# A change to a kernel

A Trainium2 kernel in raw Bass. Each change is traced through the code before it is run; then its result is given, and at the end why.

## The inputs

From the reference program:

~~~python
kernel_name = 'mk_dlrm_tower_d1_rec_r8_9b0e6f'
~~~

The reference program's inputs, by name, type and shape:

~~~text
dense_ctx: float32 [512, 16]
ids: int32 [512, 32]
tbl_0: float32 [1000, 64]
tbl_1: float32 [1000, 64]
tbl_2: float32 [125000, 64]
tbl_3: float32 [12500, 64]
tbl_4: float32 [12500, 64]
tbl_5: float32 [125000, 64]
tbl_6: float32 [1250, 64]
tbl_7: float32 [12500, 64]
tbl_8: float32 [125000, 64]
tbl_9: float32 [1000, 64]
tbl_10: float32 [1000, 64]
tbl_11: float32 [1250, 64]
tbl_12: float32 [1000, 64]
tbl_13: float32 [12500, 64]
tbl_14: float32 [1250, 64]
tbl_15: float32 [1000, 64]
tbl_16: float32 [1250, 64]
tbl_17: float32 [12500, 64]
tbl_18: float32 [1000, 64]
tbl_19: float32 [1000, 64]
tbl_20: float32 [1000, 64]
tbl_21: float32 [12500, 64]
tbl_22: float32 [1000, 64]
tbl_23: float32 [1250, 64]
tbl_24: float32 [12500, 64]
tbl_25: float32 [1250, 64]
tbl_26: float32 [1000, 64]
tbl_27: float32 [12500, 64]
tbl_28: float32 [1000, 64]
tbl_29: float32 [1000, 64]
tbl_30: float32 [1250, 64]
tbl_31: float32 [1250, 64]
W_top1: float32 [512, 512]
b_top1: float32 [512]
W_top2: float32 [512, 256]
b_top2: float32 [256]
W_top3: float32 [256, 1]
L0_rec_W: float32 [496, 64, 64]
~~~

## The kernel

This version passes the check below.

~~~python
import concourse.bass as bass
from concourse import mybir
from contextlib import ExitStack
FP32 = mybir.dt.float32
FP32R = mybir.dt.float32r
INT32 = mybir.dt.int32
ALU = mybir.AluOpType
ACT = mybir.ActivationFunctionType
BATCH, TABLES, DIM, DENSE = 512, 32, 64, 16
PAIRS = TABLES // 2
HIDDEN1, HIDDEN2 = 512, 256
P = 128
BTILES = BATCH // P
ZTILES = 4
COLGROUPS = 4
UNITS_PER_ZTILE = 64
INTERACTIONS = TABLES * (TABLES - 1) // 2
UNITS = PAIRS * PAIRS
UNIT = 2 * DIM
CHUNK = 8 * UNIT
def weight_row(i, j):
    return i * (2 * TABLES - i - 1) // 2 + (j - i - 1)
def blocks():
    out, unit = [], 0
    for b in range(PAIRS):
        for a in range(b + 1):
            out.append((a, b, unit))
            unit += 1 if a == b else 2
    assert unit == UNITS == ZTILES * UNITS_PER_ZTILE
    return out
def z_place(unit):
    q, v = divmod(unit, UNITS_PER_ZTILE)
    return q, v % COLGROUPS, v // COLGROUPS
def layout():
    import numpy as np
    weights = np.full(UNITS * 2, -1)
    rows = np.zeros((ZTILES, P), np.int64)
    place = np.zeros((DENSE, ZTILES, P), np.float32)
    for a, b, unit in blocks():
        for s in range(1 if a == b else 2):
            q, cg, pos = z_place(unit + s)
            for h in range(2):
                row = 32 * cg + 2 * pos + h
                if a == b and h == 0:
                    rows[q, row] = INTERACTIONS + a
                    place[a, q, row] = 1.0
                else:
                    rows[q, row] = weight_row(2 * a + s, 2 * b + h)
                    weights[2 * (unit + s) + h] = rows[q, row]
    return weights, rows, place.reshape(DENSE, ZTILES * P)
def tower(nc, t, out):
    work = blocks()
    NB = len(work)
    CHUNKS = UNITS * UNIT // CHUNK
    NE, NS, NR, NW, NM = 4, 2, 3, 5, 4
    PARTS = 3
    done_with = [max(k for k, (_, _, unit) in enumerate(work) if unit * UNIT // CHUNK <= c) for c in range(CHUNKS)]
    ends = [k for k, (a, b, unit) in enumerate(work) if unit % UNITS_PER_ZTILE + (1 if a == b else 2) >= UNITS_PER_ZTILE]
    first = [b * (b + 1) // 2 for b in range(PAIRS)]
    after = [first[b] - 1 - (4 if b >= 7 else 0) for b in range(PAIRS)]
    def due(k):
        return [b for b in range(PAIRS) if after[b] == k]
    def chunks_due(k):
        return [c for c in range(CHUNKS) if (done_with[c - NW] if c >= NW else -1) == k]
    with ExitStack() as ctx:
        def sb(name, shape, dt=FP32):
            return ctx.enter_context(nc.sbuf_tensor(name, shape, dt))
        def sem(name):
            return ctx.enter_context(nc.semaphore(name))
        ids = sb("ids", [P, BTILES, TABLES], INT32)
        emb = sb("emb", [P, NE, BTILES, P])
        embS = sb("embS", [P, NS, BTILES * 2, 2, DIM], FP32R)
        embT = sb("embT", [P, PAIRS, BATCH])
        embHL = sb("embHL", [P, TABLES, BATCH], FP32R)
        w = sb("w", [P, NR, CHUNK])
        wH = sb("wH", [P, NW, CHUNK], FP32R)
        wL = sb("wL", [P, NW, CHUNK], FP32R)
        prod = sb("prod", [P, NM, 2, BATCH])
        ident = sb("ident", [P, P])
        sel = sb("sel", [P, 16, 32])
        place = sb("place", [DENSE, ZTILES * P])
        denseT = sb("denseT", [DENSE, BATCH])
        zT = sb("zT", [P, ZTILES, BATCH])
        w1 = sb("w1", [P, ZTILES, HIDDEN1])
        w2 = sb("w2", [P, HIDDEN1 // P, HIDDEN2])
        w3 = sb("w3", [P, HIDDEN2 // P])
        b1 = sb("b1", [P, HIDDEN1 // P])
        b2 = sb("b2", [P, HIDDEN2 // P])
        h1 = embT[:, 0:HIDDEN1 // P, :]
        h2 = embT[:, HIDDEN1 // P:(HIDDEN1 + HIDDEN2) // P, :]
        y = embT[0:1, (HIDDEN1 + HIDDEN2) // P, :]
        ps = ctx.enter_context(nc.psum_tensor("ps", [P, 8, BATCH], FP32))
        LEFT, TR, Z = [0, 2], [4, 5], [6, 7]
        ids_in = sem("ids_in")
        dense_in = sem("dense_in")
        top_in = sem("top_in")
        emb_in = [sem(f"emb_in{n}") for n in range(NE)]
        w_in = [sem(f"w_in{n}") for n in range(NR)]
        ident_set = sem("ident_set")
        sel_set = sem("sel_set")
        wH_ready = sem("wH_ready")
        wL_ready = sem("wL_ready")
        embH_ready = sem("embH_ready")
        embL_ready = sem("embL_ready")
        transposed = sem("transposed")
        embT_ready = sem("embT_ready")
        left_ready = sem("left_ready")
        prod_ready = sem("prod_ready")
        summed = sem("summed")
        zT_ready = sem("zT_ready")
        h1_done = sem("h1_done")
        h1_ready = sem("h1_ready")
        h2_done = sem("h2_done")
        h2_ready = sem("h2_ready")
        y_done = sem("y_done")
        y_ready = sem("y_ready")
        stored = sem("stored")
        block = ctx.enter_context(nc.Block())
        @block.sync
        def _(sp):
            sp.dma_start(ids[:, :, :], t["ids"]).then_inc(ids_in, 16)
            for c in range(CHUNKS):
                if c >= NR:
                    sp.wait_ge(wL_ready, c - NR + 1)
                for s in range(2):
                    sp.dma_start(w[s * DIM:(s + 1) * DIM, c % NR, :],
                                 t["L0_rec_W"][:, c * CHUNK:(c + 1) * CHUNK]).then_inc(w_in[c % NR], 16)
                if c == 0:
                    sp.dma_start(denseT[:, :], t["dense_ctx"]).then_inc(dense_in, 16)
                    sp.dma_start(place[:, :], t["place"]).then_inc(dense_in, 16)
                if c == NW:
                    sp.dma_start(w1[:, :, :], t["W_top1"]).then_inc(top_in, 16)
                    sp.dma_start(w2[:, :, :], t["W_top2"]).then_inc(top_in, 16)
                    sp.dma_start(w3[:, :], t["W_top3"]).then_inc(top_in, 16)
                    sp.dma_start(b1[:, :], t["b_top1"]).then_inc(top_in, 16)
                    sp.dma_start(b2[:, :], t["b_top2"]).then_inc(top_in, 16)
            sp.wait_ge(y_ready, 1)
            sp.dma_start(out, y).then_inc(stored, 16)
            sp.wait_ge(stored, 16)
        @block.gpsimd
        def _(pool):
            nc.gpsimd.memset(ident[:, :], 0.0).then_inc(ident_set, 1)
            pool.wait_ge(ident_set, 1)
            nc.gpsimd.affine_select(out=ident[:, :], in_=ident[:, :], compare_op=ALU.not_equal, fill=1.0, base=0,
                                    pattern=[[-1, P]], channel_multiplier=1).then_inc(ident_set, 1)
            pool.wait_ge(ids_in, 16)
            for b in range(PAIRS):
                if b >= NE:
                    pool.wait_ge(embL_ready, b - NE + 1)
                    pool.wait_ge(transposed, PARTS * (b - NE) + 1)
                for f in (2 * b, 2 * b + 1):
                    for n in range(BTILES):
                        nc.gpsimd.indirect_dma_start(
                            out=emb[:, b % NE, n, (f % 2) * DIM:(f % 2 + 1) * DIM], out_offset=None,
                            in_=t[f"tbl_{f}"],
                            in_offset=bass.IndirectOffsetOnAxis(ap=ids[:, n, f:f + 1], axis=0),
                        ).then_inc(emb_in[b % NE], 16)
        @block.tensor
        def _(pe):
            def transpose_pair(b):
                for p in range(PARTS):
                    x = PARTS * b + p
                    if x >= 2:
                        pe.wait_ge(embT_ready, x - 1)
                    if p == 0:
                        pe.wait_ge(emb_in[b % NE], 16 * 2 * BTILES * (b // NE + 1))
                    if p == 1:
                        pe.wait_ge(embL_ready, b + 1)
                    for n in range(BTILES):
                        if p == 0:
                            src = emb[:, b % NE, n, :]
                        else:
                            src = embS[:, b % NS, 2 * n + p - 1, :, :].rearrange("p h d -> p (h d)").bitcast(FP32)
                        last = nc.tensor.transpose(ps[:, TR[x % 2], n * P:(n + 1) * P], src, ident[:, :])
                    last.then_inc(transposed, 1)
            def left(k):
                a, b, unit = work[k]
                pe.wait_ge(embT_ready, PARTS * (b + 1))
                if k >= 2:
                    pe.wait_ge(prod_ready, k - 1)
                for s in range(1 if a == b else 2):
                    c, at = divmod((unit + s) * UNIT, CHUNK)
                    pe.wait_ge(wL_ready, c + 1)
                    for n, part in enumerate((wH, wL)):
                        last = nc.tensor.matmul(ps[:, LEFT[k % 2] + s, :], part[:, c % NW, at:at + UNIT],
                                                embHL[:, 2 * a + s, :], start=n == 0, stop=n == 1)
                last.then_inc(left_ready, 1)
            opened = set()
            def total(k):
                a, b, unit = work[k]
                pe.wait_ge(prod_ready, k + 1)
                for s in range(1 if a == b else 2):
                    q, cg, pos = z_place(unit + s)
                    if q not in opened:
                        opened.add(q)
                        if q >= 2:
                            pe.wait_ge(zT_ready, q - 1)
                        nc.tensor.matmul(ps[:, Z[q % 2], :], place[:, q * P:(q + 1) * P], denseT[:, :],
                                         start=True, stop=False, skip_group_check=True)
                    r = slice(DIM, P) if a == b else slice(0, P)
                    last = nc.tensor.matmul(ps[32 * cg:32 * cg + 32, Z[q % 2], :], sel[r, pos, :],
                                            prod[r, k % NM, s, :], start=False, stop=pos == 15, skip_group_check=True)
                last.then_inc(summed, 1)
            pe.wait_ge(ident_set, 2)
            pe.wait_ge(sel_set, 3)
            pe.wait_ge(dense_in, 32)
            transpose_pair(0)
            for m in range(0, NB + 2, 2):
                for k in range(m, min(m + 2, NB)):
                    left(k)
                    for b in due(k):
                        transpose_pair(b)
                for k in range(max(m - 2, 0), m):
                    total(k)
            pe.wait_ge(top_in, 80)
            pe.wait_ge(zT_ready, ZTILES)
            for m in range(HIDDEN1 // P):
                for q in range(ZTILES):
                    last = nc.tensor.matmul(ps[:, m, :], w1[:, q, m * P:(m + 1) * P], zT[:, q, :],
                                            start=q == 0, stop=q == ZTILES - 1)
                last.then_inc(h1_done, 1)
            for m in range(HIDDEN2 // P):
                for q in range(HIDDEN1 // P):
                    pe.wait_ge(h1_ready, q + 1)
                    last = nc.tensor.matmul(ps[:, 4 + m, :], w2[:, q, m * P:(m + 1) * P], h1[:, q, :],
                                            start=q == 0, stop=q == HIDDEN1 // P - 1)
                last.then_inc(h2_done, 1)
            for q in range(HIDDEN2 // P):
                pe.wait_ge(h2_ready, q + 1)
                last = nc.tensor.matmul(ps[0:1, 6, :], w3[:, q:q + 1], h2[:, q, :],
                                        start=q == 0, stop=q == HIDDEN2 // P - 1)
            last.then_inc(y_done, 1)
        @block.vector
        def _(dve):
            def weights_lo(c):
                dve.wait_ge(wH_ready, c + 1)
                if c >= NW:
                    dve.wait_ge(left_ready, done_with[c - NW] + 1)
                nc.vector.tensor_tensor(wL[:, c % NW, :], w[:, c % NR, :], wH[:, c % NW, :].bitcast(FP32),
                                        ALU.subtract).then_inc(wL_ready, 1)
            def pair_lo(b):
                dve.wait_ge(embH_ready, b + 1)
                nc.vector.tensor_tensor(embS[:, b % NS, :, 1, :],
                                        emb[:, b % NE, :, :].rearrange("p n (f d) -> p (n f) d", f=2),
                                        embS[:, b % NS, :, 0, :].bitcast(FP32), ALU.subtract).then_inc(embL_ready, 1)
            nc.vector.memset(sel[:, :, :], 0.0).then_inc(sel_set, 1)
            dve.wait_ge(sel_set, 1)
            flat = sel[:, :, :].rearrange("p a c -> p (a c)")
            nc.vector.memset(flat[0:DIM, 0:511:34], 1.0).then_inc(sel_set, 1)
            nc.vector.memset(flat[DIM:P, 1:512:34], 1.0).then_inc(sel_set, 1)
            for c in chunks_due(-1):
                weights_lo(c)
            pair_lo(0)
            for k, (a, b, unit) in enumerate(work):
                dve.wait_ge(left_ready, k + 1)
                if k >= NM:
                    dve.wait_ge(summed, k - NM + 1)
                bank = LEFT[k % 2]
                if a == b:
                    nc.vector.tensor_tensor(prod[DIM:P, k % NM, 0, :], ps[DIM:P, bank, :], embT[DIM:P, b, :],
                                            ALU.mult).then_inc(prod_ready, 1)
                else:
                    nc.vector.tensor_tensor(prod[:, k % NM, :, :], ps[:, bank:bank + 2, :],
                                            embT[:, b:b + 1, :].broadcast_to([P, 2, BATCH]),
                                            ALU.mult).then_inc(prod_ready, 1)
                for n in due(k):
                    pair_lo(n)
                for c in chunks_due(k):
                    weights_lo(c)
            dve.wait_ge(y_done, 1)
            nc.vector.tensor_copy(y, ps[0:1, 6, :]).then_inc(y_ready, 1)
        @block.scalar
        def _(act):
            def weights_hi(c):
                act.wait_ge(w_in[c % NR], 32 * (c // NR + 1))
                if c >= NW:
                    act.wait_ge(left_ready, done_with[c - NW] + 1)
                nc.scalar.copy(wH[:, c % NW, :], w[:, c % NR, :]).then_inc(wH_ready, 1)
            def pair_hi(b):
                act.wait_ge(emb_in[b % NE], 16 * 2 * BTILES * (b // NE + 1))
                if b >= NS:
                    act.wait_ge(transposed, PARTS * (b - NS + 1))
                nc.scalar.copy(embS[:, b % NS, :, 0, :],
                               emb[:, b % NE, :, :].rearrange("p n (f d) -> p (n f) d", f=2)).then_inc(embH_ready, 1)
            def pair_out(b):
                for p in range(PARTS):
                    act.wait_ge(transposed, PARTS * b + p + 1)
                    dst = embT[:, b, :] if p == 0 else embHL[:, 2 * b + p - 1, :]
                    nc.scalar.copy(dst, ps[:, TR[(PARTS * b + p) % 2], :]).then_inc(embT_ready, 1)
            def z_out(q):
                act.wait_ge(summed, ends[q] + 1)
                nc.scalar.copy(zT[:, q, :], ps[:, Z[q % 2], :]).then_inc(zT_ready, 1)
            for c in chunks_due(-1):
                weights_hi(c)
            pair_hi(0)
            pair_out(0)
            for k in range(NB):
                for b in due(k):
                    pair_hi(b)
                    pair_out(b)
                for c in chunks_due(k):
                    weights_hi(c)
                if k - 4 in ends:
                    z_out(ends.index(k - 4))
            z_out(ZTILES - 1)
            act.wait_ge(top_in, 80)
            for m in range(HIDDEN1 // P):
                act.wait_ge(h1_done, m + 1)
                nc.scalar.activation(h1[:, m, :], ps[:, m, :], ACT.Relu, bias=b1[:, m:m + 1]).then_inc(h1_ready, 1)
            for m in range(HIDDEN2 // P):
                act.wait_ge(h2_done, m + 1)
                nc.scalar.activation(h2[:, m, :], ps[:, 4 + m, :], ACT.Relu, bias=b2[:, m:m + 1]).then_inc(h2_ready, 1)
def kernel(**inputs):
    import numpy as np
    import concourse.bacc as bacc
    from concourse.bass_utils import run_bass_kernel_spmd
    def tiled(a):
        a = a.reshape(-1, P, a.shape[-1])
        return a.transpose(1, 0, 2)
    nc = bacc.Bacc("TRN2", target_bir_lowering=False, num_devices=1)
    weights, rows, place = layout()
    x = {name: np.asarray(a) for name, a in inputs.items()}
    arrays = {f"tbl_{f}": x[f"tbl_{f}"] for f in range(TABLES)}
    arrays["ids"] = tiled(x["ids"])
    arrays["dense_ctx"] = x["dense_ctx"].T
    w = np.zeros((DIM, 2 * UNITS, DIM), x["L0_rec_W"].dtype)
    w[:, weights >= 0] = x["L0_rec_W"][weights[weights >= 0]].transpose(1, 0, 2)
    arrays["L0_rec_W"] = w.reshape(DIM, UNITS * UNIT)
    arrays["W_top1"] = tiled(x["W_top1"][rows.reshape(-1)])
    arrays["W_top2"] = tiled(x["W_top2"])
    arrays["W_top3"] = x["W_top3"].reshape(-1, P).T
    arrays["b_top1"] = x["b_top1"].reshape(-1, P).T
    arrays["b_top2"] = x["b_top2"].reshape(-1, P).T
    arrays["place"] = place
    arrays = {name: np.ascontiguousarray(a) for name, a in arrays.items()}
    t = {name: nc.dram_tensor(f"in_{name}", a.shape, mybir.dt.from_np(a.dtype), kind="ExternalInput").ap()
         for name, a in arrays.items()}
    out = nc.dram_tensor("out_y", (1, BATCH), FP32, kind="ExternalOutput").ap()
    tower(nc, t, out)
    r = run_bass_kernel_spmd(nc, [{f"in_{name}": a for name, a in arrays.items()}], core_ids=[0])
    return r.results[0]["out_y"].reshape(BATCH, 1)
~~~

## The check

Each version is built for the chip and then run in the instruction-level simulator with its race detector on. The run must end, and the outputs must be finite and agree with the reference within bounds. A version can fail by a data race, a semaphore race, a deadlock, NaN or inf, wrong values, a read of memory that it has not written, or a refusal by the build. The simulator fills memory that was never written with NaN and refuses most reads of bytes that still belong to an earlier tile.

## Change 1, to the kernel above

~~~diff
--- before.py
+++ after.py
@@ -23,7 +23,7 @@
 def blocks():
     out, unit = [], 0
     for b in range(PAIRS):
-        for a in range(b + 1):
+        for a in ([b] + list(range(b)) if b % 2 else range(b + 1)):
             out.append((a, b, unit))
             unit += 1 if a == b else 2
     assert unit == UNITS == ZTILES * UNITS_PER_ZTILE
@@ -52,14 +52,19 @@
     work = blocks()
     NB = len(work)
     CHUNKS = UNITS * UNIT // CHUNK
-    NE, NS, NR, NW, NM = 4, 2, 3, 5, 4
-    PARTS = 3
+    NE, NR, NW, NL, NM = 4, 3, 6, 3, 4
+    LAG = 4
     done_with = [max(k for k, (_, _, unit) in enumerate(work) if unit * UNIT // CHUNK <= c) for c in range(CHUNKS)]
-    ends = [k for k, (a, b, unit) in enumerate(work) if unit % UNITS_PER_ZTILE + (1 if a == b else 2) >= UNITS_PER_ZTILE]
-    first = [b * (b + 1) // 2 for b in range(PAIRS)]
-    after = [first[b] - 1 - (4 if b >= 7 else 0) for b in range(PAIRS)]
+    ends = [k for k, (a, b, unit) in enumerate(work) if (unit + (1 if a == b else 2)) % UNITS_PER_ZTILE == 0]
+    after = [b * (b + 1) // 2 - 1 - (4 if b >= 7 else 0) for b in range(PAIRS)]
+    DVE_CHUNKS = NW
+    split_after = [min(PAIRS - 1, work[done_with[c - NW]][1] + 2) if c >= DVE_CHUNKS else None for c in range(CHUNKS)]
+    early = [ends[ZTILES - 2] + LAG + 6 + 4 * m for m in range(HIDDEN1 // P)]
     def due(k):
         return [b for b in range(PAIRS) if after[b] == k]
+    def sums_due(k):
+        last = NB if k == NB - 1 else k - LAG + 2
+        return range(max(0, k - LAG), last) if k % 2 else range(0)
     def chunks_due(k):
         return [c for c in range(CHUNKS) if (done_with[c - NW] if c >= NW else -1) == k]
     with ExitStack() as ctx:
@@ -69,7 +74,6 @@
             return ctx.enter_context(nc.semaphore(name))
         ids = sb("ids", [P, BTILES, TABLES], INT32)
         emb = sb("emb", [P, NE, BTILES, P])
-        embS = sb("embS", [P, NS, BTILES * 2, 2, DIM], FP32R)
         embT = sb("embT", [P, PAIRS, BATCH])
         embHL = sb("embHL", [P, TABLES, BATCH], FP32R)
         w = sb("w", [P, NR, CHUNK])
@@ -89,8 +93,9 @@
         h1 = embT[:, 0:HIDDEN1 // P, :]
         h2 = embT[:, HIDDEN1 // P:(HIDDEN1 + HIDDEN2) // P, :]
         y = embT[0:1, (HIDDEN1 + HIDDEN2) // P, :]
+        h1_part = emb[:, :, :, :].rearrange("p s n c -> p s (n c)")
         ps = ctx.enter_context(nc.psum_tensor("ps", [P, 8, BATCH], FP32))
-        LEFT, TR, Z = [0, 2], [4, 5], [6, 7]
+        LEFT, TR, Z = [0, 2, 4], 6, 7
         ids_in = sem("ids_in")
         dense_in = sem("dense_in")
         top_in = sem("top_in")
@@ -99,16 +104,19 @@
         ident_set = sem("ident_set")
         sel_set = sem("sel_set")
         wH_ready = sem("wH_ready")
-        wL_ready = sem("wL_ready")
-        embH_ready = sem("embH_ready")
-        embL_ready = sem("embL_ready")
+        wL_dve = sem("wL_dve")
+        wL_pool = sem("wL_pool")
         transposed = sem("transposed")
         embT_ready = sem("embT_ready")
+        embLo_ready = sem("embLo_ready")
         left_ready = sem("left_ready")
         prod_ready = sem("prod_ready")
         summed = sem("summed")
         zT_ready = sem("zT_ready")
+        part_done = sem("part_done")
+        part_ready = sem("part_ready")
         h1_done = sem("h1_done")
+        h1_added = sem("h1_added")
         h1_ready = sem("h1_ready")
         h2_done = sem("h2_done")
         h2_ready = sem("h2_ready")
@@ -116,12 +124,17 @@
         y_ready = sem("y_ready")
         stored = sem("stored")
         block = ctx.enter_context(nc.Block())
+        def wait_split(eng, c):
+            if c < DVE_CHUNKS:
+                eng.wait_ge(wL_dve, c + 1)
+            else:
+                eng.wait_ge(wL_pool, c - DVE_CHUNKS + 1)
         @block.sync
         def _(sp):
             sp.dma_start(ids[:, :, :], t["ids"]).then_inc(ids_in, 16)
             for c in range(CHUNKS):
                 if c >= NR:
-                    sp.wait_ge(wL_ready, c - NR + 1)
+                    wait_split(sp, c - NR)
                 for s in range(2):
                     sp.dma_start(w[s * DIM:(s + 1) * DIM, c % NR, :],
                                  t["L0_rec_W"][:, c * CHUNK:(c + 1) * CHUNK]).then_inc(w_in[c % NR], 16)
@@ -146,8 +159,7 @@
             pool.wait_ge(ids_in, 16)
             for b in range(PAIRS):
                 if b >= NE:
-                    pool.wait_ge(embL_ready, b - NE + 1)
-                    pool.wait_ge(transposed, PARTS * (b - NE) + 1)
+                    pool.wait_ge(transposed, b - NE + 1)
                 for f in (2 * b, 2 * b + 1):
                     for n in range(BTILES):
                         nc.gpsimd.indirect_dma_start(
@@ -155,34 +167,31 @@
                             in_=t[f"tbl_{f}"],
                             in_offset=bass.IndirectOffsetOnAxis(ap=ids[:, n, f:f + 1], axis=0),
                         ).then_inc(emb_in[b % NE], 16)
+                for c in range(CHUNKS):
+                    if split_after[c] == b:
+                        pool.wait_ge(wH_ready, c + 1)
+                        pool.wait_ge(left_ready, done_with[c - NW] + 1)
+                        nc.gpsimd.tensor_tensor(wL[:, c % NW, :], w[:, c % NR, :], wH[:, c % NW, :].bitcast(FP32),
+                                                ALU.subtract).then_inc(wL_pool, 1)
         @block.tensor
         def _(pe):
             def transpose_pair(b):
-                for p in range(PARTS):
-                    x = PARTS * b + p
-                    if x >= 2:
-                        pe.wait_ge(embT_ready, x - 1)
-                    if p == 0:
-                        pe.wait_ge(emb_in[b % NE], 16 * 2 * BTILES * (b // NE + 1))
-                    if p == 1:
-                        pe.wait_ge(embL_ready, b + 1)
-                    for n in range(BTILES):
-                        if p == 0:
-                            src = emb[:, b % NE, n, :]
-                        else:
-                            src = embS[:, b % NS, 2 * n + p - 1, :, :].rearrange("p h d -> p (h d)").bitcast(FP32)
-                        last = nc.tensor.transpose(ps[:, TR[x % 2], n * P:(n + 1) * P], src, ident[:, :])
-                    last.then_inc(transposed, 1)
+                pe.wait_ge(emb_in[b % NE], 16 * 2 * BTILES * (b // NE + 1))
+                if b >= 1:
+                    pe.wait_ge(embLo_ready, 2 * b)
+                for n in range(BTILES):
+                    last = nc.tensor.transpose(ps[:, TR, n * P:(n + 1) * P], emb[:, b % NE, n, :], ident[:, :])
+                last.then_inc(transposed, 1)
             def left(k):
                 a, b, unit = work[k]
-                pe.wait_ge(embT_ready, PARTS * (b + 1))
-                if k >= 2:
-                    pe.wait_ge(prod_ready, k - 1)
+                pe.wait_ge(embLo_ready, 2 * ((a if a < b else b) + 1))
+                if k >= NL:
+                    pe.wait_ge(prod_ready, k - NL + 1)
                 for s in range(1 if a == b else 2):
                     c, at = divmod((unit + s) * UNIT, CHUNK)
-                    pe.wait_ge(wL_ready, c + 1)
+                    wait_split(pe, c)
                     for n, part in enumerate((wH, wL)):
-                        last = nc.tensor.matmul(ps[:, LEFT[k % 2] + s, :], part[:, c % NW, at:at + UNIT],
+                        last = nc.tensor.matmul(ps[:, LEFT[k % NL] + s, :], part[:, c % NW, at:at + UNIT],
                                                 embHL[:, 2 * a + s, :], start=n == 0, stop=n == 1)
                 last.then_inc(left_ready, 1)
             opened = set()
@@ -193,38 +202,47 @@
                     q, cg, pos = z_place(unit + s)
                     if q not in opened:
                         opened.add(q)
-                        if q >= 2:
-                            pe.wait_ge(zT_ready, q - 1)
-                        nc.tensor.matmul(ps[:, Z[q % 2], :], place[:, q * P:(q + 1) * P], denseT[:, :],
+                        if q >= 1:
+                            pe.wait_ge(zT_ready, q)
+                        nc.tensor.matmul(ps[:, Z, :], place[:, q * P:(q + 1) * P], denseT[:, :],
                                          start=True, stop=False, skip_group_check=True)
                     r = slice(DIM, P) if a == b else slice(0, P)
-                    last = nc.tensor.matmul(ps[32 * cg:32 * cg + 32, Z[q % 2], :], sel[r, pos, :],
+                    last = nc.tensor.matmul(ps[32 * cg:32 * cg + 32, Z, :], sel[r, pos, :],
                                             prod[r, k % NM, s, :], start=False, stop=pos == 15, skip_group_check=True)
                 last.then_inc(summed, 1)
             pe.wait_ge(ident_set, 2)
             pe.wait_ge(sel_set, 3)
             pe.wait_ge(dense_in, 32)
             transpose_pair(0)
-            for m in range(0, NB + 2, 2):
-                for k in range(m, min(m + 2, NB)):
-                    left(k)
-                    for b in due(k):
-                        transpose_pair(b)
-                for k in range(max(m - 2, 0), m):
-                    total(k)
-            pe.wait_ge(top_in, 80)
+            for k in range(NB):
+                left(k)
+                for b in due(k):
+                    transpose_pair(b)
+                if k in early:
+                    m = early.index(k)
+                    if m == 0:
+                        pe.wait_ge(top_in, 80)
+                        pe.wait_ge(zT_ready, ZTILES - 1)
+                        pe.wait_ge(embLo_ready, TABLES)
+                    else:
+                        pe.wait_ge(part_ready, m)
+                    for q in range(ZTILES - 1):
+                        last = nc.tensor.matmul(ps[:, TR, :], w1[:, q, m * P:(m + 1) * P], zT[:, q, :],
+                                                start=q == 0, stop=q == ZTILES - 2)
+                    last.then_inc(part_done, 1)
+                for m in sums_due(k):
+                    total(m)
             pe.wait_ge(zT_ready, ZTILES)
             for m in range(HIDDEN1 // P):
-                for q in range(ZTILES):
-                    last = nc.tensor.matmul(ps[:, m, :], w1[:, q, m * P:(m + 1) * P], zT[:, q, :],
-                                            start=q == 0, stop=q == ZTILES - 1)
-                last.then_inc(h1_done, 1)
-            for m in range(HIDDEN2 // P):
-                for q in range(HIDDEN1 // P):
-                    pe.wait_ge(h1_ready, q + 1)
+                nc.tensor.matmul(ps[:, m, :], w1[:, ZTILES - 1, m * P:(m + 1) * P], zT[:, ZTILES - 1, :],
+                                 start=True, stop=True).then_inc(h1_done, 1)
+            for q in range(HIDDEN1 // P):
+                pe.wait_ge(h1_ready, q + 1)
+                for m in range(HIDDEN2 // P):
                     last = nc.tensor.matmul(ps[:, 4 + m, :], w2[:, q, m * P:(m + 1) * P], h1[:, q, :],
                                             start=q == 0, stop=q == HIDDEN1 // P - 1)
-                last.then_inc(h2_done, 1)
+                    if q == HIDDEN1 // P - 1:
+                        last.then_inc(h2_done, 1)
             for q in range(HIDDEN2 // P):
                 pe.wait_ge(h2_ready, q + 1)
                 last = nc.tensor.matmul(ps[0:1, 6, :], w3[:, q:q + 1], h2[:, q, :],
@@ -232,30 +250,28 @@
             last.then_inc(y_done, 1)
         @block.vector
         def _(dve):
-            def weights_lo(c):
-                dve.wait_ge(wH_ready, c + 1)
-                if c >= NW:
-                    dve.wait_ge(left_ready, done_with[c - NW] + 1)
-                nc.vector.tensor_tensor(wL[:, c % NW, :], w[:, c % NR, :], wH[:, c % NW, :].bitcast(FP32),
-                                        ALU.subtract).then_inc(wL_ready, 1)
             def pair_lo(b):
-                dve.wait_ge(embH_ready, b + 1)
-                nc.vector.tensor_tensor(embS[:, b % NS, :, 1, :],
-                                        emb[:, b % NE, :, :].rearrange("p n (f d) -> p (n f) d", f=2),
-                                        embS[:, b % NS, :, 0, :].bitcast(FP32), ALU.subtract).then_inc(embL_ready, 1)
+                dve.wait_ge(embT_ready, 3 * (b + 1))
+                for h in range(2):
+                    here, there = slice(h * DIM, (h + 1) * DIM), slice((1 - h) * DIM, (2 - h) * DIM)
+                    nc.vector.tensor_tensor(embHL[there, 2 * b + h, :], ps[here, TR, :],
+                                            embHL[here, 2 * b + h, :].bitcast(FP32),
+                                            ALU.subtract).then_inc(embLo_ready, 1)
             nc.vector.memset(sel[:, :, :], 0.0).then_inc(sel_set, 1)
             dve.wait_ge(sel_set, 1)
             flat = sel[:, :, :].rearrange("p a c -> p (a c)")
             nc.vector.memset(flat[0:DIM, 0:511:34], 1.0).then_inc(sel_set, 1)
             nc.vector.memset(flat[DIM:P, 1:512:34], 1.0).then_inc(sel_set, 1)
-            for c in chunks_due(-1):
-                weights_lo(c)
+            for c in range(DVE_CHUNKS):
+                dve.wait_ge(wH_ready, c + 1)
+                nc.vector.tensor_tensor(wL[:, c, :], w[:, c % NR, :], wH[:, c, :].bitcast(FP32),
+                                        ALU.subtract).then_inc(wL_dve, 1)
             pair_lo(0)
             for k, (a, b, unit) in enumerate(work):
                 dve.wait_ge(left_ready, k + 1)
                 if k >= NM:
                     dve.wait_ge(summed, k - NM + 1)
-                bank = LEFT[k % 2]
+                bank = LEFT[k % NL]
                 if a == b:
                     nc.vector.tensor_tensor(prod[DIM:P, k % NM, 0, :], ps[DIM:P, bank, :], embT[DIM:P, b, :],
                                             ALU.mult).then_inc(prod_ready, 1)
@@ -265,8 +281,11 @@
                                             ALU.mult).then_inc(prod_ready, 1)
                 for n in due(k):
                     pair_lo(n)
-                for c in chunks_due(k):
-                    weights_lo(c)
+            for m in range(HIDDEN1 // P):
+                dve.wait_ge(h1_done, m + 1)
+                if m == 0:
+                    dve.wait_ge(part_ready, HIDDEN1 // P)
+                nc.vector.tensor_tensor(h1_part[:, m, :], ps[:, m, :], h1_part[:, m, :], ALU.add).then_inc(h1_added, 1)
             dve.wait_ge(y_done, 1)
             nc.vector.tensor_copy(y, ps[0:1, 6, :]).then_inc(y_ready, 1)
         @block.scalar
@@ -276,37 +295,37 @@
                 if c >= NW:
                     act.wait_ge(left_ready, done_with[c - NW] + 1)
                 nc.scalar.copy(wH[:, c % NW, :], w[:, c % NR, :]).then_inc(wH_ready, 1)
-            def pair_hi(b):
-                act.wait_ge(emb_in[b % NE], 16 * 2 * BTILES * (b // NE + 1))
-                if b >= NS:
-                    act.wait_ge(transposed, PARTS * (b - NS + 1))
-                nc.scalar.copy(embS[:, b % NS, :, 0, :],
-                               emb[:, b % NE, :, :].rearrange("p n (f d) -> p (n f) d", f=2)).then_inc(embH_ready, 1)
             def pair_out(b):
-                for p in range(PARTS):
-                    act.wait_ge(transposed, PARTS * b + p + 1)
-                    dst = embT[:, b, :] if p == 0 else embHL[:, 2 * b + p - 1, :]
-                    nc.scalar.copy(dst, ps[:, TR[(PARTS * b + p) % 2], :]).then_inc(embT_ready, 1)
+                act.wait_ge(transposed, b + 1)
+                for h in range(2):
+                    here = slice(h * DIM, (h + 1) * DIM)
+                    nc.scalar.copy(embHL[here, 2 * b + h, :], ps[here, TR, :]).then_inc(embT_ready, 1)
+                nc.scalar.copy(embT[:, b, :], ps[:, TR, :]).then_inc(embT_ready, 1)
             def z_out(q):
                 act.wait_ge(summed, ends[q] + 1)
-                nc.scalar.copy(zT[:, q, :], ps[:, Z[q % 2], :]).then_inc(zT_ready, 1)
+                nc.scalar.copy(zT[:, q, :], ps[:, Z, :]).then_inc(zT_ready, 1)
             for c in chunks_due(-1):
                 weights_hi(c)
-            pair_hi(0)
             pair_out(0)
             for k in range(NB):
                 for b in due(k):
-                    pair_hi(b)
                     pair_out(b)
                 for c in chunks_due(k):
                     weights_hi(c)
-                if k - 4 in ends:
-                    z_out(ends.index(k - 4))
+                if k in early:
+                    m = early.index(k)
+                    if m == 0:
+                        act.wait_ge(top_in, 80)
+                    act.wait_ge(part_done, m + 1)
+                    nc.scalar.activation(h1_part[:, m, :], ps[:, TR, :], ACT.Identity,
+                                         bias=b1[:, m:m + 1]).then_inc(part_ready, 1)
+                for q in range(ZTILES - 1):
+                    if ends[q] in sums_due(k):
+                        z_out(q)
             z_out(ZTILES - 1)
-            act.wait_ge(top_in, 80)
             for m in range(HIDDEN1 // P):
-                act.wait_ge(h1_done, m + 1)
-                nc.scalar.activation(h1[:, m, :], ps[:, m, :], ACT.Relu, bias=b1[:, m:m + 1]).then_inc(h1_ready, 1)
+                act.wait_ge(h1_added, m + 1)
+                nc.scalar.activation(h1[:, m, :], h1_part[:, m, :], ACT.Relu).then_inc(h1_ready, 1)
             for m in range(HIDDEN2 // P):
                 act.wait_ge(h2_done, m + 1)
                 nc.scalar.activation(h2[:, m, :], ps[:, 4 + m, :], ACT.Relu, bias=b2[:, m:m + 1]).then_inc(h2_ready, 1)
~~~

### Trace

1. Hunks in order.
- `blocks()`: odd `b` puts the diagonal first.
- Constants: `NW` 5→6, `NL` = 3, `LAG` = 4; new `ends`, `split_after`, `early`, `sums_due`.
- `embS` goes. `h1_part` views `emb`. PSUM: `LEFT` = 0, 2, 4 (two banks each), `TR` = 6, `Z` = 7.
- Semaphores: `wL_dve`, `wL_pool`, `embLo_ready`, `part_done`, `part_ready`, `h1_added` arrive; `wL_ready`, `embH_ready`, `embL_ready` go.
- SP and PE use `wait_split`; GpSimd subtracts chunks 6 to 31.
- PE: one transpose per pair; three-deep `left`; one Z bank; early first-layer matmuls into `TR`; shorter tail.
- DVE: `pair_lo` reads PSUM and writes the opposite half of `embHL`; final adds into `h1_part`.
- ACT: `pair_out` makes three copies; early Identity into `h1_part`; Relu from `h1_part`.

2. Does a two-unit block now straddle a Z tile or a chunk? Block `b` starts at unit b². Even `b`: pairs start at even units and the diagonal is last. Odd `b`: the diagonal takes b², then pairs start at b²+1, which is even. Every pair starts even, so neither 64 nor 8 is crossed. The assertion holds: the sum of 2b+1 for b<16 is 256. NB = 136.

3. `ends`, with `(unit + n) % 64 == 0`. For b=7, the first k is 28, the diagonal ends at 50, and pair `a` ends at 52+2a = 64 at a=6, so k=35. For b=11, the first k is 66, and 124+2a = 128 at a=2, so k=69. For b=13, the first k is 91, the diagonal is unit 169, and 172+2a = 192 at a=10, so k=102. The last is k=135. So `ends` = [35, 69, 102, 135], four entries as `ZTILES` needs.

4. Space: `embS` was 2·8·2·64·4 = 8192 bytes per partition. Two extra slots, one each of `wH` and `wL`, are 2·4096 = 8192. Net growth is zero.

5. Legality of `pair_lo`: one PSUM input `ps[here, TR, :]` and one SBUF input, both on the same partitions; output starts at 64 or 0. The Trainium skill's PSUM page limits a VectorE instruction to one PSUM tensor input, and this has one. For feature 2b, partitions 0-63 hold hi and 64-127 lo; for 2b+1 the halves swap. The weights are loaded into both halves, so the sum over 128 partitions is the same. The GpSimd subtract touches only SBUF.

6. Is bank 6 shared safely? ACT waits `transposed >= b+1`, makes three increments; DVE waits `embT_ready >= 3(b+1)`, so it reads after all ACT reads; PE waits `embLo_ready >= 2b` before rewriting. This is ordered.

7. Does an even block use `embT[:, b]` too soon? `left` for (0, 2) at k=3 waits only `embLo_ready >= 2`, but the consumer of `embT` is DVE, which already ran `pair_lo(2)` after k=2 with its wait for 9. Closed.

8. Chunk slots. `done_with[0]` is k=4, (1,2), unit 6. Chunk 6 has `split_after` = 2+2 = 4. GpSimd gathers pair 4, whose wait is `transposed >= 1`, then waits `wH_ready >= 7` and `left_ready >= 5`. Left 0 to 4 needs pairs 0 to 2, already gathered. Chunk 31: `done_with[25]` lies in b=14, capped at 15; pair 15 is gathered before it. `wL` and `wH` slots are rewritten only after `left_ready` covers their last reader. SP reuses `w` after the split of c-3, which itself waited for `wH_ready`. No cycle here.

9. Totals: `sums_due(3)` = {0}, `sums_due(5)` = {1, 2}, `sums_due(135)` = {131..135}, and `sums_due(133)` = {129, 130}; none is skipped. DVE product k waits for totals through k-4. For even k these were queued at k-1; for odd k they follow left(k), whose `prod_ready` wait needs only product k-3. No cycle. The `left` banks: left(k) waits `prod_ready >= k-2`, the product of k-3 on the same bank. Closed.

10. Z bank: the total after `ends[0]`=35 opens q=1 and waits `zT_ready >= 1`. 35 is in `sums_due(39)` = {35, 36}, and ACT runs `z_out(0)` in iteration 39, its earlier work there resting only on left(39) or older. Closed.

11. Now `early` = `ends[ZTILES - 2] + LAG + 6 + 4 * m` = 102+4+6+4m = 112, 116, 120, 124. At k=112 PE runs `pe.wait_ge(top_in, 80)`, `pe.wait_ge(zT_ready, ZTILES - 1)` and `pe.wait_ge(embLo_ready, TABLES)`. The second: 102 is in `sums_due(105)` = {101, 102}, so `z_out(2)` is reachable before 112. The third asks for 32, two per pair, all 16 pairs.

12. Has pair 15 been transposed by k=112? `after[b] = b * (b + 1) // 2 - 1 - (4 if b >= 7 else 0)`. For b=15: 120-1-4 = 115. For b=14: 105-1-4 = 100. The PE loop calls `transpose_pair(b)` only for `b in due(k)`, so pair 15's transpose comes at k=115, after the k=112 wait in the same PE stream.

13. Can `embLo_ready` reach 32 by another route? Its only increment is in `pair_lo`, two per call. DVE calls `pair_lo(15)` after product 115, which needs `left_ready >= 116`, and then waits `embT_ready >= 48`. Those increments come from ACT's `pair_out(15)`, waiting `transposed >= 16`, raised only by PE's `transpose_pair(15)`. Before that, pairs 0 to 14 give 30. PE therefore stands at 30 < 32, and left(113) onwards never issues.

14. Cross-check on the count: the first k of b=13 is 13·14/2 = 91, and a=10 follows the diagonal at offset 11, giving 102. With the old ordering it would be nearby as well, so a slip of one or two in `early[0]` would not move it past 115; it must be at least 115 for the wait to be met, since the transpose precedes the early block in one iteration. The deadlock does not depend on timing.

15. Remaining places, briefly. `h1_part` slots 0 to 3 overlay `emb`; the third wait was evidently placed to protect `TR` and `emb`, and writes come after it. ACT's iteration 112 would also wait on `part_done >= 1`, which PE never raises, so ACT stops there too. The tail with `h1_added`, the final adds and `y` is never reached.

16. Weighing: the orders before k=112 close, with bank 6 (step 6) and the weight slots (step 8) as the riskiest and both ordered by waits. The cycle in steps 11 to 13 is certain on every schedule: PE waits for a count that needs PE's own later transpose. The forecast is a deadlock, with a residual chance of a refusal or race reported earlier.

Verdict before the run: it deadlocks (chance of passing: 2 in 100).

### Result

The version deadlocked.

~~~text
DeadlockException: Deadlock detected!
simulate(): machine quiescent with 29 timeline(s) still parked — deadlock:
  core 0 I-154: parked on SemWait { wait: SyncWait { sync_type: semaphore, id: 130, ant_name: Some("y_ready"), wait_mode: sem_ge_imm, wait_value: Some(1), wait_reg: None }, receive_overhead_ns: 0 }
  core 0 I-1914: parked on SemWait { wait: SyncWait { sync_type: semaphore, id: 117, ant_name: Some("embLo_ready"), wait_mode: sem_ge_imm, wait_value: Some(32), wait_reg: None }, receive_overhead_ns: 29 }
  core 0 I-2612: parked on SemWait { wait: SyncWait { sync_type: semaphore, id: 118, ant_name: Some("left_ready"), wait_mode: sem_ge_imm, wait_value: Some(114), wait_reg: None }, receive_overhead_ns: 11 }
  core 0 I-2854: parked on SemWait { wait: SyncWait { sync_type: semaphore, id: 122, ant_name: Some("part_done"), wait_mode: sem_ge_imm, wait_value: Some(1), wait_reg: None }, receive_overhead_ns: 8 }
[cut]
~~~

## Trying a fix

Steps 11 to 13 found this fault: I-1914 is PE's `embLo_ready` wait for 32, `left_ready` 114 is DVE's product 113, and `part_done` 1 is ACT's. The message is cut. The first-layer block must start after iteration 115; moving `early` keeps the guard on bank 6 and `emb`.

~~~diff
--- before.py
+++ after.py
@@ -60,5 +60,5 @@
     DVE_CHUNKS = NW
     split_after = [min(PAIRS - 1, work[done_with[c - NW]][1] + 2) if c >= DVE_CHUNKS else None for c in range(CHUNKS)]
-    early = [ends[ZTILES - 2] + LAG + 6 + 4 * m for m in range(HIDDEN1 // P)]
+    early = [ends[ZTILES - 2] + LAG + 10 + 4 * m for m in range(HIDDEN1 // P)]
     def due(k):
         return [b for b in range(PAIRS) if after[b] == k]
~~~

`early` becomes 116, 120, 124, 128, all below `NB` = 136. Starting at 115 would still deadlock: product 115 needs `summed` 112, but total 111 is queued after that iteration's early block. At 116, transpose 15 and totals 111 and 112 precede the wait, so `pair_lo(15)` can finish. No buffer grows. The unreached tail could hide a race or wrong values, but its waits order bank 6, `h1_part` and the reused `embT`, so that risk is small. Chance of passing: 92 in 100.

The patched version passed the check.

The pass confirms that with `early` at 116, 120, 124 and 128 the wait for pair 15 is met; it was not run on a chip. The patch cures the fault: each early block now stands four iterations later, and the guard stays as it was. "must start after iteration 115" holds only while the block stands ahead of the totals: by the code, placing it after the `sums_due` loop with its first index at 115 would also do, untested.

## Why change 1 failed

A wait in an engine's stream must be met by work that is not queued behind it. The rule comes from the code: each engine runs its block in order, and `embLo_ready` has a single source, which depends on PE's own transposes. Before the change the first-layer matmuls stood after the whole loop, behind every transpose and total. A chip would hang too, as no increment can come from elsewhere.

The trace in hindsight. Steps 11 to 13 decided it, with the right cause. The message confirms the count wanted; the 30 available is counted from the code.

Step 14 is wrong to imply, in "it must be at least 115 for the wait to be met" and the reason it gives, that 115 would do. At 115 the early block precedes `sums_due(115)` = {111, 112}. Product 115 waits `summed` at 115-4+1 = 112, which needs total 111, still behind the early block. `pair_lo(15)` follows product 115, so 115 would deadlock as well (by the code, not run). The least workable value with the block in its place is 116, which the patched version uses and which passed.

That pass supports the closings for bank 6, the Z bank, the weight slots and the opposite-half writes, and bears out the tail that step 15 left untraced, in the simulator only.

To carry over. When work is inserted at a fixed loop index with a wait on a total count, find the index at which the last contributor is issued, then follow that contributor's own waits to any work placed after the insertion, in the same iteration or a later one.
